# A change to a kernel

A Trainium2 kernel in raw Bass. Each change is traced through the code before it is run; then its result is given, and at the end why.

## The inputs

The reference program's inputs, by name, type and shape:

~~~text
x: float32 [16, 128, 128]
ctx_1024: float32 [16, 77, 128]
g_xattn: float32 [1]
g_ffn: float32 [1]
L0_xattn_Wq_c: float32 [128, 128]
L0_xattn_bq_c: float32 [128]
L0_xattn_Wk_s: float32 [128, 128]
L0_xattn_bk_s: float32 [128]
L0_xattn_Wv_s: float32 [128, 128]
L0_xattn_bv_s: float32 [128]
L0_xattn_Wq_s: float32 [128, 128]
L0_xattn_bq_s: float32 [128]
L0_xattn_Wk_c: float32 [128, 128]
L0_xattn_bk_c: float32 [128]
L0_xattn_Wv_c: float32 [128, 128]
L0_xattn_bv_c: float32 [128]
L0_xattn_Wg: float32 [128, 256]
L0_xattn_bg: float32 [128]
L0_ffn_gate_w: float32 [8, 128]
L0_ffn_gate_b: float32 [8]
L0_ffn_w0: float32 [8, 256, 128]
L0_ffn_b0: float32 [8, 256]
L0_ffn_w1: float32 [8, 256, 128]
L0_ffn_b1: float32 [8, 256]
L0_ffn_w2: float32 [8, 128, 256]
L0_ffn_b2: float32 [8, 128]
~~~

## The kernel

This version passes the check below. Parts that the changes do not touch are left out, as marked.

~~~python
from contextlib import ExitStack
import concourse.bass as bass
from concourse import mybir
F32 = mybir.dt.float32
F32R = mybir.dt.float32r
BF16 = mybir.dt.bfloat16
I32 = mybir.dt.int32
ALU = mybir.AluOpType
ACT = mybir.ActivationFunctionType
AX = mybir.AxisListType.X
B = 16
L = 128
D = 128
S = 77
E = 8
H = 256
G = 2
NG = B // G
NQ = NG // 2
T = B * L
SCALE = 1.0 / float(D) ** 0.5
EPS = 1e-5
# ... lines 23 to 25 left out
EARLY_G = 5
# ... lines 27 to 33 left out
ROW = D + 4
Y_ROWS = 2 * T + (E + IDLE) * L
NS = 8
PARTS = 4
# ... lines 38 to 40 left out
SETS = [(0, 2), (2, 8), (8, 16)]
# ... lines 42 to 44 left out
C_ID, C_IT, C_LT, C_UT, C_EXP, C_BASE, C_JS, C_LIST = 0, 128, 256, 384, 392, 400, 408, 408 + NBLK
# ... lines 46 to 49 left out
def flamingo_kernel(nc, x, ctx_in, ctx_T, wpack, w01, w2, b2, consts, dests, pads, out):
# ... lines 51 to 53 left out
    with stack:
        def sb(name, shape, dt=F32):
            return stack.enter_context(nc.sbuf_tensor(name, shape, dt))
        def sem(name):
            return stack.enter_context(nc.semaphore(name))
        x_res = sb("x_res", [128, B, D])
        c_in = sb("c_in", [S, B, D])
        cT = sb("cT", [128, B, S])
        pack = sb("pack", [128, N_PACK])
        cst = sb("cst", [128, N_CONST])
        dest = sb("dest", [128, B])
# ... lines 65 to 71 left out
        gate_wT, gate_bB = pack[:, o:o + E], pack[:, o + E:o + 2 * E]
        ident = cst[:, C_ID:C_ID + 128]
        interpT = cst[0:S, C_IT:C_IT + L]
        A1T = sb("A1T", [128, D])
        A2T = sb("A2T", [128, D])
        Wqk = sb("Wqk", [128, 2, D])
        shift = sb("shift", [128, 3, 2])
        AG1T = sb("AG1T", [128, D])
        AG2T = sb("AG2T", [128, D])
        vec = sb("vec", [128, 7])
        g1b, g2b, bth, tgx, tgf, half_p = (vec[:, i:i + 1] for i in range(6))
        lt16 = sb("lt16", [128, 128], BF16)
        one16 = sb("one16", [128, 128], BF16)
# ... lines 85 to 94 stand in the diff
        nb = sb("nb", [128, NG, 2 * G])
        rs = sb("rs", [128, NG, 2 * G])
        rcp = sb("rcp", [128, NG, 2 * G])
        P1 = sb("P1", [128, 2, G, 128])
        P2 = sb("P2", [S, 2, G, 128])
        PT = sb("PT", [128, 2, 2, G, 128])
        TT = sb("TT", [128, 2, 2, G * L])
        s2c = sb("s2c", [128, 2, G * L])
# ... lines 103 to 106 left out
        rows = sb("rows", [128, B, 2, ROW])
        x3T = sb("x3T", [128, 2, G * L])
        Q = 2 * G
        lg = sb("lg", [128, G, E])
        top = sb("top", [128, G, 8])
        idx = sb("idx", [128, G, 8], mybir.dt.uint32)
        gap = sb("gap", [128, NG, G, 2])
        lean = sb("lean", [128, NG, G, 2])
        late = sb("late", [128, G, 2])
        oh = sb("oh", [128, 2, G, E])
        hot = sb("hot", [128, NG + 1, G + 1, E], BF16)
        prod = sb("prod", [128, 2, G, E])
        pos = sb("pos", [128, NG, 2, G], I32)
# ... lines 120 to 136 left out
        yin = sb("yin", [128, 2, B, D])
# ... lines 138 to 146 left out
        bank = [stack.enter_context(nc.psum_tensor(f"bank{i}", [128, 512], F32)) for i in range(8)]
# ... lines 148 to 151 left out
        s_setup = sem("setup_memsets")
# ... lines 153 to 156 left out
        s_var1, s_rstd1, s_lnb, s_xln = sem("var1"), sem("rstd1"), sem("ln_shift"), sem("xln")
        s_tp, s_tT, s_g, s_gs, s_sc = sem("xc_transposed"), sem("xc_T_in_sbuf"), sem("G_made"), sem("G_in_sbuf"), sem("scores")
        s_nb, s_exp, s_prob = sem("neg_max"), sem("exps"), sem("probs")
        s_pt, s_ptc, s_t, s_tt = sem("probs_T"), sem("probs_T_in_sbuf"), sem("t_products"), sem("t_in_sbuf")
        s_gatep, s_mixp, s_th, s_gate, s_mix, s_mT, s_x2 = sem("gate_products"), sem("mix_products"), sem("gate_tanh"), sem("s2c_in_sbuf"), sem("mix"), sem("mix_T"), sem("x2")
        s_var2, s_rstd2, s_rows = sem("var2"), sem("rstd2"), sem("rows_ready")
        s_x3p, s_x3T, s_lg = sem("x3_transposed"), sem("x3T_in_sbuf"), sem("logits")
        s_cntg = sem("group_counts")
        s_copy = sem("rows_copied")
        s_lgr = sem("logits_read")
# ... lines 167 to 170 left out
        s_ecnt, s_etab, s_etabv, s_etable = sem("early_counts"), sem("early_table_products"), sem("early_table_steps"), sem("early_table_ready")
# ... lines 172 to 177 left out
        s_xb = [sem(f"block_in{b}") for b in range(NBLK)]
        s_wb = [sem(f"block_weights{b}") for b in range(NW)]
        s_f1, s_f2, s_f4, s_f5, s_f6, s_f9, s_f10 = (
            sem(n) for n in "blk_xT blk_xT_in_sbuf blk_h blk_silu blk_act blk_y blk_y_weighted".split())
        s_yr = sem("blk_y_biased")
        s_land = [sem(f"block_landed{b}") for b in range(NS)]
        s_ends = sem("ends_ready")
        s_yin = [sem(f"y_in{c}") for c in range(PARTS + 1)]
# ... lines 186 to 191 stand in the diff
                do(g)
        def once(do, now, *s):
            if now:
                do(*s)
        lg_ps = bank[7][:, 256:256 + G * E].rearrange("p (q e) -> p q e", q=G)
        rk_ps = bank[1][:, 416:416 + G * E]
        def four(table, engine, most):
            return nc.values_load_multi_w_load_instructions(
# ... lines 200 to 216 left out
        yv = ys[0:2 * T, :].rearrange("(s l b) d -> l s b d", s=2, b=B)
# ... lines 218 to 220 left out
        def _(sp):
            def load_x(n):
                b0, b1 = SETS[n]
                sp.dma_start(x_res[:, b0:b1, :], xv[:, b0:b1, :]).then_inc(s_x[n], 16)
# ... lines 225 to 229 left out
            sp.dma_start(cT[:, Q:B, :], ctx_T[:, Q:B, :]).then_inc(s_cT[1], 16)
            load_x(2)
            sp.dma_start(pack[:, N_FIRST:N_PACK], wpack[:, N_FIRST:N_PACK]).then_inc(s_pack2, 16)
            sp.dma_start(c_in[:, Q:B, :], cv[:, Q:B, :]).then_inc(s_c[1], 16)
# ... lines 234 to 260 left out
            sp.wait_ge(s_scat, 16 * 2 * G * EARLY_G)
# ... lines 262 to 273 left out
            sp.wait_ge(s_scat2, 16 * 2 * G * (NG - EARLY_G))
# ... lines 275 to 294 left out
            for c in range(PARTS):
                b0, b1 = c * B // PARTS, (c + 1) * B // PARTS
                sp.dma_start(yin[:, 1, b0:b1, :], yv[:, 1, b0:b1, :]).then_inc(s_yin[c], 16)
            for c in range(PARTS):
                b0, b1 = c * B // PARTS, (c + 1) * B // PARTS
                sp.wait_ge(s_fin, c + 1)
                sp.dma_start(ov[:, b0:b1, :], x_res[:, b0:b1, :]).then_inc(s_out, 16)
            for b in range(NS):
                sp.wait_ge(s_land[b], 16 * len(range(b, NBLK, NS)))
# ... lines 304 to 310 stand in the diff
            pool.memset(rs[:, :, :], 1.0).then_inc(s_setup, 1)
            pool.memset(e_i[:, :], 0).then_inc(s_setup, 1)
            pool.memset(r_i[:, :], 0).then_inc(s_setup, 1)
            pool.wait_ge(s_setup, 6)
# ... lines 315 to 325 stand in the diff
                        if g == 0:
                            pool.wait_ge(s_dst, 1)
                        pool.wait_ge(s_pos, g + 1)
                        pool.wait_ge(s_copy, g + 1)
                        pool.wait_ge(s_wts, g + 1)
                    pool.indirect_dma_start(
                        xs, bass.IndirectOffsetOnAxis(ap=pos[:, g, k, j:j + 1], axis=0),
                        rows[:, G * g + j, k, :], None).then_inc(s_scat if g < EARLY_G else s_scat2, 16)
                return scatter_batch
            pool.memset(pad[:, :, :], 0.0).then_inc(s_padz, 1)
            pool.wait_ge(s_pad, 16)
            pool.wait_ge(s_padz, 1)
            pool.tensor_copy(pad[:, :, D:D + 1].rearrange("p i a -> p (i a)"), pad_i[:, :]).then_inc(s_padm, 1)
            def SC(g):
# ... lines 340 to 351 stand in the diff
                pool.wait_ge(s_f10, j + 1)
                pool.indirect_dma_start(
                    ys, bass.IndirectOffsetOnAxis(ap=xb[:, j, D:D + 1].bitcast(I32), axis=0),
                    yb[:, j, :], None).then_inc(s_land[j % NS], 16)
        @block.scalar
        def _(act):
            act.dma_start(cst[:, :], consts).then_inc(s_cst, 16)
# ... lines 359 to 373 left out
            act.wait_ge(s_setup, 6)
            def Lap(g):
                act.wait_ge(s_lnb, 1 if g == 0 else 2 if g < 4 else 3)
                for j in range(G * g, G * g + G):
                    ins = act.activation(xln[:, j, :], x_res[:, j, :], ACT.Identity, bias=lnb[:, j:j + 1],
                                         scale=rstd[:, 0, j:j + 1])
# ... lines 380 to 385 left out
            def A2(g):
# ... lines 387 to 390 left out
            def A4(g):
# ... lines 392 to 394 left out
                for n, b in enumerate((g1b, g2b)):
                    ins = act.activation(Gs[:, n, g, :], bank[1][:, n * G * S:(n + 1) * G * S], ACT.Identity, bias=b)
                ins.then_inc(s_gs, 1)
            def B2(g):
# ... lines 399 to 402 left out
                for j in range(G):
                    act.activation(P1[:, p, j, 0:S], bank[2][:, j * S:j * S + S], ACT.Exp, bias=nb[:, g, j:j + 1],
                                   scale=-1.0, accum_out=rs[:, g, j:j + 1])
                for j in range(G):
                    ins = act.activation(P2[:, p, j, :], bank[2][0:S, 256 + j * L:256 + j * L + L], ACT.Exp,
                                         bias=nb[0:S, g, G + j:G + j + 1], scale=-1.0,
                                         accum_out=rs[0:S, g, G + j:G + j + 1])
                ins.then_inc(s_exp, 1)
            def B5(g):
# ... lines 412 to 416 left out
            def B7(g):
# ... lines 418 to 421 left out
            def C2t(g):
# ... lines 423 to 429 left out
            def C2s(g):
# ... lines 431 to 435 left out
            def Dcp(g):
                act.wait_ge(s_rows, g + 1)
                act.activation(rows[:, G * g:G * g + G, 1, 0:D], rows[:, G * g:G * g + G, 0, 0:D], ACT.Copy).then_inc(s_copy, 1)
            def D5(g):
                act.wait_ge(s_x3p, g + 1)
                if g >= 2:
                    act.wait_ge(s_lg, g - 1)
                act.activation(x3T[:, g % 2, :], bank[7][:, 0:256], ACT.Copy).then_inc(s_x3T, 1)
# ... lines 444 to 463 stand in the diff
            def F5(j):
                for h in range(2):
                    act.wait_ge(s_f4, 2 * j + h + 1)
                    act.activation(sl[:, j % 3, h * 128:h * 128 + 128], h_bank(j, h)[:, 128:256],
                                   ACT.Silu, bias=wb[:, j % NW, 2 * H + 2 + h:2 * H + 3 + h]).then_inc(s_f5, 1)
# ... lines 469 to 481 stand in the diff
        @block.vector
        def _(dve):
            def link(ins):
                did("link", ins)
                after("link")
            at = {}
            def did(name, ins, signal=s_v):
                counted[signal] = counted.get(signal, 0) + 1
                ins.then_inc(signal, 1)
                at[name] = (signal, counted[signal])
            counted = {}
            def after(name):
                dve.wait_ge(*at[name])
            def batches(g):
                return range(G * g, G * g + G)
            def LSt(n):
                b0, b1 = SETS[n]
                dve.wait_ge(s_x[n], 16)
                for j in range(b0, b1):
                    ins = dve.bn_stats(stat[:, 0, j, :], x_res[:, j, :])
                did(("stats1", n), ins)
# ... lines 503 to 511 stand in the diff
                dve.scalar_tensor_tensor(lnb[:, b0:b1], mv[:, 0, b0:b1, 0], -1.0, rstd[:, 0, b0:b1],
                                         ALU.mult, ALU.mult).then_inc(s_lnb, 1)
            def B1(g):
                dve.wait_ge(s_sc, g + 1)
                dve.tensor_reduce(nb[:, g, 0:G], bank[2][:, 0:G * S].rearrange("p (g s) -> p g s", g=G), AX, ALU.min)
                dve.tensor_reduce(nb[0:S, g, G:2 * G], bank[2][0:S, 256:512].rearrange("p (g s) -> p g s", g=G),
                                  AX, ALU.min).then_inc(s_nb, 1)
            def B3a(g):
                dve.wait_ge(s_exp, g + 1)
                did("inverse", dve.reciprocal(rcp[:, g, :], rs[:, g, :]))
# ... lines 522 to 532 stand in the diff
                did("dif", dve.scalar_tensor_tensor(dif[:, p, :], bank[5][:, 0:256], V["bv_s"], s2c[:, p, :],
                                                    ALU.add, ALU.subtract))
            def C3b(g):
                p = g % 2
                after("dif")
                dve.wait_ge(s_th, g + 1)
                did("gd", dve.scalar_tensor_tensor(gd[:, p, :], th[:, p, :], 1.0, dif[:, p, :], ALU.add, ALU.mult))
            def C3c(g):
                p = g % 2
                after("gd")
                if g >= 2:
                    dve.wait_ge(s_mT, g - 1)
                dve.scalar_tensor_tensor(mix[:, p, :], gd[:, p, :], 0.5, s2c[:, p, :],
                                         ALU.mult, ALU.add).then_inc(s_mix, 1)
            def C5(g):
                dve.wait_ge(s_mT, g + 1)
                xg = x_res[:, G * g:G * g + G, :].rearrange("p b d -> p (b d)")
                did(("x2", g), dve.scalar_tensor_tensor(xg, bank[6][:, 256:512], tgx, xg, ALU.mult, ALU.add), s_x2)
            def Dst(g):
                after(("x2", g))
                for j in batches(g):
                    ins = dve.bn_stats(stat[:, 1, j, :], x_res[:, j, :])
                did("stats2", ins)
            def Dag(g):
# ... lines 557 to 567 stand in the diff
                    ins = dve.tensor_scalar(rows[:, j, 0, 0:D], x_res[:, j, :], mv[:, 1, j, 0:1],
                                            rstd[:, 1, j:j + 1], ALU.subtract, ALU.mult)
# ... lines 570 to 580 stand in the diff
                return v.rearrange("p (b a) -> p b a", a=1).to_broadcast([128, G, 2])
            def Rmax(g):
                after("logits")
                for j in range(G):
                    ins = dve.max(top[:, j, :], lg[:, j, :])
                did("largest", ins)
            def Ridx(g):
                after("largest")
                for j in range(G):
                    ins = dve.max_index(idx[:, j, :], top[:, j, :], lg[:, j, :])
                did("index", ins)
            def Roh(g):
                after("index")
                chosen = idx[:, :, 0:2].rearrange("p j (k a) -> p k j a", a=1).to_broadcast([128, 2, G, E])
                experts = cst[:, C_EXP:C_EXP + E].rearrange("p (a b e) -> p a b e", a=1, b=1).to_broadcast([128, 2, G, E])
                did("onehot", dve.tensor_tensor(oh[:, :, :, :], experts, chosen, ALU.is_equal))
            def Rlate(g):
                did("late", dve.tensor_tensor(late[:, :, :], idx[:, :, 0:2], other(idx), ALU.is_gt))
            def Rdest(g):
                after("late")
                dve.scalar_tensor_tensor(rows[:, G * g:G * g + G, :, D:D + 1].bitcast(I32).rearrange("p b k a -> p b (k a)"),
                                         late[:, :, :], float(T), both_choices(dest[:, G * g:G * g + G]),
                                         ALU.mult, ALU.add)
            def Rboth(g):
                after("onehot")
                did("both", dve.tensor_tensor(hot[:, g, 0:G, :], oh[:, 0, :, :], oh[:, 1, :, :], ALU.add), s_oh)
            def Rcount(g):
                after("both")
                after("counts")
                with nc.allow_low_precision(reason="whole numbers below 256"):
                    did("counts", dve.tensor_reduce(hot[:, g + 1, G, :], hot[:, g, :, :].rearrange("p q e -> p e q"),
                                                    AX, ALU.add), s_cntg)
            def Rplace(g):
                dve.wait_ge(s_rank, g + 1)
                ranks = rk_ps.rearrange("p (a x) -> p a x", a=1).to_broadcast([128, 2, G * E])
                did("place", dve.tensor_tensor(prod[:, :, :, :].rearrange("p k q e -> p k (q e)"),
                                               oh[:, :, :, :].rearrange("p k q e -> p k (q e)"), ranks, ALU.mult), s_rkr)
            def Rpos(g):
                after("place")
                with nc.allow_low_precision(reason="whole numbers below 2**24, summed in float32"):
                    dve.tensor_reduce(pos[:, g, :, :], prod[:, :, :, :], AX, ALU.add).then_inc(s_pos, 1)
            def Wgap(g):
                after("largest")
                dve.tensor_tensor(gap[:, g, :, :], top[:, :, 0:2], other(top), ALU.subtract).then_inc(s_gap, 1)
            def Wrows(g):
# ... lines 626 to 628 left out
                dve.tensor_scalar(rows[:, G * g:G * g + G, :, D + 1:D + 2].rearrange("p b k a -> p b (k a)"),
                                  lean[:, g, :, :], half_p, half_p, ALU.mult, ALU.add).then_inc(s_wts, 1)
            dve.wait_ge(s_setup, 6)
            def centre_weights():
                dve.wait_ge(s_pack, 16)
                link(dve.tensor_reduce(shift[:, 0, :], pack[:, 0:2 * D].rearrange("p (w d) -> p w d", w=2), AX, ALU.add))
                link(dve.tensor_tensor(shift[:, 1, :], pack[:, FIRST_W * D:FIRST_W * D + 2], shift[:, 0, :], ALU.subtract))
                link(dve.tensor_scalar(shift[:, 2, :], shift[:, 1, :], 1.0 / D, None, ALU.mult))
# ... lines 637 to 642 stand in the diff
                dve.wait_ge(s_dest, 16)
                for k in range(2):
                    ins = dve.memset(rows[:, :, k, D + 2:ROW], 0.0)
                ins.then_inc(s_dst, 1)
            def early_counts():
                dve.wait_ge(s_ecnt, 1)
                link(dve.tensor_scalar(full_i[:, :], bank[0][0:E, 128:129], 1.0 / L, -0.498, ALU.mult, ALU.add))
                dve.tensor_scalar(full[:, :], full_i[:, :], cst[0:E, C_LIST:C_LIST + 1], None, ALU.subtract).then_inc(s_etabv, 1)
            def early_experts():
                dve.wait_ge(s_etab, 1)
                dve.wait_ge(s_etabv, 1)
                dve.tensor_scalar(taken[:, 0:1], bank[0][0:E, 129:130], float(K), None, ALU.min)
                link(dve.tensor_tensor(taken[:, 1:2], bank[0][0:E, 129:130], full[:, :], ALU.subtract))
                dve.scalar_tensor_tensor(taken[:, 2:3], taken[:, 1:2], float(K), taken[:, 0:1], ALU.min, ALU.subtract)
                dve.tensor_scalar(cmp_e[:, :], cst[0:E, C_JS:C_JS + K], taken[:, 0:1], None, ALU.is_ge).then_inc(s_etabv, 1)
            def early_rows():
# ... lines 659 to 701 stand in the diff
                link(dve.tensor_scalar(nbk_i[:, :], bank[1][0:E, 0:1], 1.0 / L, (L - 1.0) / L - 0.498, ALU.mult, ALU.add))
                dve.scalar_tensor_tensor(nbk[:, :], nbk_i[:, :], cst[0:E, C_LIST:C_LIST + 1], taken[:, 2:3],
                                         ALU.subtract, ALU.add).then_inc(s_tabv, 1)
            def table_experts():
                dve.wait_ge(s_tab, 1)
                dve.wait_ge(s_tabv, 1)
                dve.tensor_copy(bcum_row[:, :], bank[1][0:1, 100:100 + E])
                dve.tensor_copy(bcum[:, :], bank[1][0:E, 1:2])
# ... lines 710 to 713 left out
            def table_rows():
                dve.wait_ge(s_tab, 2)
                dve.tensor_scalar(e_i[:, K:NBLK], bank[1][0:1, 16:16 + REST], E - 1.0, None, ALU.min)
                dve.tensor_scalar(r_i[:, K:NBLK], bank[1][0:1, 16 + REST:16 + 2 * REST], -float(L), None,
                                  ALU.mult).then_inc(s_table, 1)
            def table_ends():
                for part, e in enumerate((E - 2, E - 1)):
                    ins = dve.tensor_scalar(ends[:, part, :], cst[0:1, C_SEM:C_SEM + NS], bcum_row[:, e:e + 1], None, ALU.add)
                link(ins)
                link(dve.tensor_scalar(ends_n[:, :, :], ends[:, :, :], 1.0 / NS, (NS - 1.0) / NS - 0.498, ALU.mult, ALU.add))
                dve.tensor_scalar(ends_i[:, :].rearrange("p (a b) -> p a b", a=2), ends_n[:, :, :], 16.0, None,
                                  ALU.mult).then_inc(s_ends, 1)
# ... lines 726 to 730 left out
            def F6(j):
                for h in range(2):
                    dve.wait_ge(s_f5, 2 * j + h + 1)
                    dve.scalar_tensor_tensor(aT[:, j % 3, h * 128:h * 128 + 128],
                                             h_bank(j, h)[:, 0:128],
                                             wb[:, j % NW, 2 * H + h:2 * H + h + 1],
                                             sl[:, j % 3, h * 128:h * 128 + 128], ALU.add, ALU.mult).then_inc(s_f6, 1)
            def F10a(j):
                b2e = b2_B[:, bass.ds(expert[j], 1), :].rearrange("p a d -> p (a d)")
                dve.wait_ge(s_f9, j + 1)
                dve.tensor_tensor(yr[:, j % 2, :], bank[6 + j % 2][:, 0:D], b2e, ALU.add).then_inc(s_yr, 1)
            def F10b(j):
                dve.wait_ge(s_yr, j + 1)
# ... lines 744 to 764 stand in the diff
                stage(F10a, k - 2)
                stage(F6, k)
                stage(F10b, k - 2)
                once(table_experts, k == 1)
                once(table_rows, k == 3)
                once(table_ends, k == 5)
            dve.wait_ge(s_yin[PARTS], 16)
            for c in range(PARTS):
                b0, b1 = c * B // PARTS, (c + 1) * B // PARTS
                ins = dve.tensor_tensor(x_res[:, b0:b1, :], x_res[:, b0:b1, :], yin[:, 0, b0:b1, :], ALU.add)
                did(("early", c), ins)
            for c in range(PARTS):
                b0, b1 = c * B // PARTS, (c + 1) * B // PARTS
                after(("early", c))
                dve.wait_ge(s_yin[c], 16)
                dve.tensor_tensor(x_res[:, b0:b1, :], x_res[:, b0:b1, :], yin[:, 1, b0:b1, :], ALU.add).then_inc(s_fin, 1)
        @block.tensor
        def _(pe):
            def idle_products(n, b=7):
                for _ in range(n):
                    pe.matmul(bank[b][:, 0:128], one16[:, :], one16[:, :], start=True, stop=True)
            pe.wait_ge(s_one, 1)
            idle_products(60)
            pe.wait_ge(s_cen, 1)
            Wq2, Wk2 = Wqk[:, 0, :], Wqk[:, 1, :]
            pe.matmul(bank[4][:, 0:D], W["Wk_s"], Wq2, start=True, stop=True)
            pe.matmul(bank[4][:, D:2 * D], W["Wq_s"], Wk2, start=True, stop=True).then_inc(s_fold, 1)
# ... lines 792 to 798 stand in the diff
                pe.matmul(bank[5][:, D:2 * D], W["Wv_c"], W["WgT_2"], start=True, stop=True)
                pe.matmul(bank[6][:, 0:1], W["WgT_1"], V["bv_s"], start=True, stop=False)
                pe.matmul(bank[6][:, 0:1], W["WgT_2"], V["bv_c"], start=False, stop=False)
                pe.matmul(bank[6][:, 0:1], ident, V["bg"], start=False, stop=True).then_inc(s_fold, 1)
            def A1(g):
                if g == 0:
                    pe.wait_ge(s_cst, 16)
# ... lines 806 to 808 left out
                for j in range(G):
                    ins = pe.transpose(bank[0][:, j * L:j * L + L], xln[:, G * g + j, :], ident)
                ins.then_inc(s_tp, 1)
            def A3(g):
# ... lines 813 to 818 left out
                pe.matmul(bank[1][:, 0:G * S], A1T[:, :], cTg, start=True, stop=True)
                pe.matmul(bank[1][:, G * S:2 * G * S], A2T[:, :], cTg, start=True, stop=True).then_inc(s_g, 1)
            def A5(g):
# ... lines 822 to 828 left out
                for j in range(G):
                    pe.matmul(bank[2][:, j * S:j * S + S], tT[:, p, j * L:j * L + L], Gs[:, 0, g, j * S:j * S + S],
                              start=True, stop=True)
                for j in range(G):
                    ins = pe.matmul(bank[2][0:S, 256 + j * L:256 + j * L + L], Gs[:, 1, g, j * S:j * S + S],
                                    tT[:, p, j * L:j * L + L], start=True, stop=True)
                ins.then_inc(s_sc, 1)
            def B4(g):
                p = g % 2
                pe.wait_ge(s_prob, g + 1)
                if g >= 1:
                    pe.wait_ge(s_ptc, g)
                for j in range(G):
                    pe.transpose(bank[3][:, j * L:j * L + L], P1[:, p, j, :], ident)
                for j in range(G):
                    ins = pe.matmul(bank[3][:, 256 + j * L:256 + j * L + L], P2[:, p, j, :], interpT, start=True, stop=True)
                ins.then_inc(s_pt, 1)
            def B6(g):
# ... lines 847 to 851 left out
                for j in range(G):
                    pe.matmul(bank[4][:, j * L:j * L + L], c_in[:, G * g + j, :], PT[0:S, p, 0, j, :], start=True, stop=True)
# ... lines 854 to 857 left out
            def C1a(g):
# ... lines 859 to 862 left out
                if g >= 1:
                    pe.wait_ge(s_x2, g)
# ... lines 865 to 872 left out
                    pe.wait_ge(s_mix, g)
                pe.matmul(bank[5][:, 0:256], W["WvT_s"], TT[:, p, 0, :], start=True, stop=True)
                pe.matmul(bank[5][:, 256:512], W["WvT_c"], TT[:, p, 1, :], start=True, stop=True).then_inc(s_mixp, 1)
            def C4(g):
                p = g % 2
                pe.wait_ge(s_mix, g + 1)
                for j in range(G):
# ... lines 880 to 897 stand in the diff
                    pe.wait_ge(s_gs, NG)
                pe.wait_ge(s_oh, g + 1)
                if g == 0:
                    pe.wait_ge(s_dst, 1)
                else:
                    pe.wait_ge(s_cntg, g)
                    pe.wait_ge(s_rkr, g)
                R = rk_ps.rearrange("p (q e) -> p q e", q=G)
                pe.matmul(R, one16[:, :], hot[:, g, G:G + 1, :].to_broadcast([128, G, E]),
                          start=True, stop=False, skip_group_check=True)
                for j in range(G - 1):
                    pe.matmul(R[:, j + 1:G, :], one16[:, :], hot[:, g, j:j + 1, :].to_broadcast([128, G - 1 - j, E]),
                              start=False, stop=False, skip_group_check=True)
                pe.matmul(R, lt16[:, :], hot[:, g, 0:G, :], start=False, stop=True, skip_group_check=True).then_inc(s_rank, 1)
            def early_count_products():
                pe.wait_ge(s_cntg, EARLY_G)
                pe.wait_ge(s_tT, NG)
                pe.matmul(bank[0][0:E, 128:129], hot[:, EARLY_G, G, :], one16[:, 0:1], start=True, stop=True).then_inc(s_ecnt, 1)
# ... lines 916 to 928 left out
                pe.matmul(bank[1][0:E, 1:2], cst[0:E, C_UT:C_UT + E], nbk[:, :], start=True, stop=True)
                pe.matmul(bank[1][0:1, 100:100 + E], nbk[:, :], cst[0:E, C_UT:C_UT + E], start=True, stop=True).then_inc(s_tab, 1)
            def table_products():
                pe.wait_ge(s_tabv, 2)
                pe.matmul(bank[1][0:1, 16:16 + REST], ones[0:E, 0:1], cmp[:, :], start=True, stop=True)
                at = bank[1][0:1, 16 + REST:16 + 2 * REST]
                pe.matmul(at, ones[0:1, 0:1], cst[0:1, C_NJS:C_NJS + REST], start=True, stop=False)
# ... lines 936 to 957 stand in the diff
            pe.wait_ge(s_etable, 1)
            expert = [None] * NTAB
            def load_expert(j):
                if j == K:
                    pe.wait_ge(s_table, 1)
                if j % 4 == 0:
                    expert[j:j + 4] = four(e_i[0:1, j:j + 4], mybir.EngineType.PE, E - 1)
            def F1(j):
# ... lines 966 to 968 left out
                pe.transpose(bank[0][:, 0:128], xb[:, j, 0:D], ident).then_inc(s_f1, 1)
# ... lines 970 to 986 left out
                    pe.wait_ge(s_f6, 2 * j + h + 1)
                    ins = pe.matmul(bank[6 + j % 2][:, 0:D], aT[:, j % 3, h * 128:h * 128 + 128],
                                    w2_f[:, e, h, :].rearrange("p a n -> p (a n)"), start=(h == 0), stop=(h == 1))
                ins.then_inc(s_f9, 1)
            def counts():
                pe.wait_ge(s_cntg, NG)
                pe.wait_ge(s_rkr, NG)
# ... lines 994 to 1008 stand in the diff
                stage(F9, k - 1)
                stage(F1, k + 3)
                once(sums, k == 0)
                once(table_products, k == 2)
                stage(load_expert, k)
def kernel(**inputs):
    import numpy as np
# ... lines 1016 to 1030 left out
    w01 = np.concatenate([a["L0_ffn_w0"].transpose(0, 2, 1), a["L0_ffn_w1"].transpose(0, 2, 1)]
                         + [a["L0_ffn_" + n].reshape(E, 2, 128).transpose(0, 2, 1) for n in ("b0", "b1")], axis=2)
# ... lines 1033 to 1035 left out
    at = np.clip((np.arange(L, dtype=f) + f(0.5)) * f(S / L) - f(0.5), f(0), f(S - 1))
    lo = np.floor(at).astype(np.int32)
    w = at - lo.astype(f)
    for i in range(L):
        consts[lo[i], C_IT + i] += f(1) - w[i]
        consts[min(lo[i] + 1, S - 1), C_IT + i] += w[i]
# ... lines 1042 to 1050 left out
    dests = (np.arange(128)[:, None] * B + np.arange(B)[None, :]).astype(f)
# ... lines 1052 to 1060 left out
    out = nc.dram_tensor("out", (B, L, D), F32, kind="ExternalOutput").ap()
# ... lines 1062 to 1064 left out
~~~

## The check

Each version is built for the chip and then run in the instruction-level simulator with its race detector on. The run must end, and the outputs must be finite and agree with the reference within bounds. A version can fail by a data race, a semaphore race, a deadlock, NaN or inf, wrong values, a read of memory that it has not written, or a refusal by the build. The simulator fills memory that was never written with NaN and refuses most reads of bytes that still belong to an earlier tile.

## Change 1, to the kernel above

~~~diff
--- before.py
+++ after.py
@@ -85,10 +85,10 @@
         ones = sb("ones", [128, 8])
         stat = sb("stat", [128, 2, B, 6])
         mv = sb("mv", [128, 2, B, 2])
-        var = sb("var", [128, 2, B])
         rstd = sb("rstd", [128, 2, B])
         lnb = sb("lnb", [128, B])
-        halfn = sb("halfn", [128, B // 2])
+        mean_w = sb("mean_w", [128, 128])
+        gate_c = sb("gate_c", [128, E])
         xln = sb("xln", [128, B, D])
         tT = sb("tT", [128, 2, G * L])
         Gs = sb("Gs", [128, 2, NG, G * S])
@@ -186,6 +186,7 @@
         s_fin, s_out = sem("final_rows"), sem("stored")
         s_gap, s_lean, s_wts = sem("logit_gaps"), sem("gap_tanh"), sem("choice_weights")
         s_v = sem("vector_step")
+        s_gmean, s_gatec = sem("gate_means"), sem("gate_centred")
         s_a = sem("scalar_step")
         def step(do, g):
             if 0 <= g < NG:
@@ -304,7 +305,7 @@
             sp.wait_ge(s_out, 16 * PARTS)
         @block.gpsimd
         def _(pool):
-            pool.memset(halfn[:, :], -0.5).then_inc(s_setup, 1)
+            pool.memset(mean_w[:, :], -1.0 / D).then_inc(s_setup, 1)
             pool.memset(one16[:, :], 1.0).then_inc(s_one, 1)
             pool.memset(ones[:, :], 1.0).then_inc(s_setup, 1)
             pool.memset(P1[:, :, :, S:128], 0.0).then_inc(s_setup, 1)
@@ -315,11 +316,11 @@
             def Lpw(n):
                 b0, b1 = SETS[n]
                 pool.wait_ge(s_var1, n + 1)
-                pool.tensor_tensor(rstd[:, 0, b0:b1], var[:, 0, b0:b1], halfn[:, 0:b1 - b0], ALU.pow).then_inc(s_rstd1, 1)
+                pool.tensor_scalar(rstd[:, 0, b0:b1], mv[:, 0, b0:b1, 1], EPS, -0.5, ALU.add, ALU.pow).then_inc(s_rstd1, 1)
             def Dpw(g):
                 pool.wait_ge(s_var2, g + 1)
-                pool.tensor_tensor(rstd[:, 1, G * g:G * g + G], var[:, 1, G * g:G * g + G], halfn[:, 0:G],
-                                   ALU.pow).then_inc(s_rstd2, 1)
+                pool.tensor_scalar(rstd[:, 1, G * g:G * g + G], mv[:, 1, G * g:G * g + G, 1], EPS, -0.5,
+                                   ALU.add, ALU.pow).then_inc(s_rstd2, 1)
             def scatter_row(j, k):
                 def scatter_batch(g):
                     if (j, k) == (0, 0):
@@ -340,12 +341,12 @@
                 for j in range(G):
                     for k in range(2):
                         scatter_row(j, k)(g)
-            for i in range(13):
-                once(Lpw, i == 0, 0)
-                once(Lpw, i == 2, 2)
-                step(SC, i - 5)
-                step(Dpw, i - 3)
-                once(Lpw, i == 0, 1)
+            Lpw(0)
+            Lpw(1)
+            Lpw(2)
+            for i in range(NG + 2):
+                step(SC, i - 2)
+                step(Dpw, i)
             for j in range(NBLK):
                 if j >= NS:
                     pool.wait_ge(s_land[j % NS], 16 * (j // NS))
@@ -444,20 +445,20 @@
             def Wth(g):
                 act.wait_ge(s_gap, g + 1)
                 act.activation(lean[:, g, :, :], gap[:, g, :, :], ACT.Tanh, scale=0.5).then_inc(s_lean, 1)
-            for i in range(NG + 3):
-                step(B7, i - 3)
-                step(B2, i - 2)
-                step(A4, 2 * i - 2)
-                step(Wth, i - 5)
-                step(C2s, i - 3)
-                step(A2, i - 1)
-                step(C2t, i - 3)
+            for i in range(NG + 2):
                 step(A4, 2 * i - 1)
-                step(D5, i - 4)
-                step(B5, i - 2)
+                step(Lap, i)
+                step(Wth, i - 4)
+                step(B7, i - 2)
+                step(B2, i - 1)
+                step(A4, 2 * i)
+                step(C2s, i - 2)
+                step(D5, i - 3)
                 once(copy_gate, i == 2)
                 step(Dcp, i - 4)
-                step(Lap, i)
+                step(A2, i)
+                step(C2t, i - 2)
+                step(B5, i - 1)
             def F2(j):
                 act.wait_ge(s_f1, j + 1)
                 act.activation(xT[:, j % 2, :], bank[0][:, 0:128], ACT.Copy).then_inc(s_f2, 1)
@@ -469,13 +470,14 @@
             last = NG - 1
             act.preload_act_table(ACT.Silu)
             Wth(last - 1)
+            D5(last)
+            Dcp(last - 1)
             F2(0)
-            D5(last)
+            Wth(last)
+            F2(1)
             Dcp(last)
-            F2(1)
             F5(0)
             F2(2)
-            Wth(last)
             for k in range(0, NBLK):
                 stage(F5, k + 1)
                 stage(F2, k + 3)
@@ -503,9 +505,7 @@
                 after(("stats1", n))
                 for j in range(b0, b1):
                     ins = dve.bn_aggr(mv[:, 0, j, :], stat[:, 0, j, :])
-                did(("mean_var1", n), ins)
-                after(("mean_var1", n))
-                dve.tensor_scalar(var[:, 0, b0:b1], mv[:, 0, b0:b1, 1], EPS, None, ALU.add).then_inc(s_var1, 1)
+                ins.then_inc(s_var1, 1)
             def Lnb(n):
                 b0, b1 = SETS[n]
                 dve.wait_ge(s_rstd1, n + 1)
@@ -522,11 +522,11 @@
             def B3b(g):
                 p = g % 2
                 after("inverse")
-                for j in range(G):
-                    dve.tensor_scalar(P1[:, p, j, 0:S], P1[:, p, j, 0:S], rcp[:, g, j:j + 1], None, ALU.mult)
-                for j in range(G):
-                    ins = dve.tensor_scalar(P2[:, p, j, :], P2[:, p, j, :], rcp[0:S, g, G + j:G + j + 1], None, ALU.mult)
-                ins.then_inc(s_prob, 1)
+                dve.tensor_tensor(P1[:, p, :, 0:S], P1[:, p, :, 0:S],
+                                  rcp[:, g, 0:G].rearrange("p (j a) -> p j a", a=1).to_broadcast([128, G, S]), ALU.mult)
+                dve.tensor_tensor(P2[:, p, :, :], P2[:, p, :, :],
+                                  rcp[0:S, g, G:2 * G].rearrange("p (j a) -> p j a", a=1).to_broadcast([S, G, L]),
+                                  ALU.mult).then_inc(s_prob, 1)
             def C3a(g):
                 p = g % 2
                 dve.wait_ge(s_gate, g + 1)
@@ -557,11 +557,7 @@
                 after("stats2")
                 for j in batches(g):
                     ins = dve.bn_aggr(mv[:, 1, j, :], stat[:, 1, j, :])
-                did("mean_var2", ins)
-            def Dva(g):
-                after("mean_var2")
-                dve.tensor_scalar(var[:, 1, G * g:G * g + G], mv[:, 1, G * g:G * g + G, 1], EPS, None,
-                                  ALU.add).then_inc(s_var2, 1)
+                ins.then_inc(s_var2, 1)
             def Dap(g):
                 dve.wait_ge(s_rstd2, g + 1)
                 for j in batches(g):
@@ -570,11 +566,13 @@
                 ins.then_inc(s_rows, 1)
             def batch_spread(v):
                 return v.rearrange("p (q a) -> p q a", a=1).to_broadcast([128, G, E])
-            def expert_row(v):
-                return v.rearrange("p (a e) -> p a e", a=1).to_broadcast([128, G, E])
             def Rlog(g):
                 dve.wait_ge(s_lg, g + 1)
-                did("logits", dve.tensor_tensor(lg[:, :, :], lg_ps, expert_row(gate_bB), ALU.add), s_lgr)
+                dve.wait_ge(s_rstd2, g + 1)
+                for j in range(G):
+                    ins = dve.scalar_tensor_tensor(lg[:, j, :], lg_ps[:, j, :], rstd[:, 1, G * g + j:G * g + j + 1], gate_bB,
+                                                   ALU.mult, ALU.add)
+                did("logits", ins, s_lgr)
             def other(v):
                 return v[:, :, 1::-1]
             def both_choices(v):
@@ -637,6 +635,9 @@
                 for n, w in enumerate(("Wq_c", "Wk_c")):
                     ins = dve.tensor_scalar(Wqk[:, n, :], W[w], shift[:, 2, n:n + 1], -SCALE, ALU.add, ALU.mult)
                 ins.then_inc(s_cen, 1)
+            def centre_gate():
+                dve.wait_ge(s_gmean, 1)
+                dve.tensor_tensor(gate_c[:, :], gate_wT, bank[7][:, 320:320 + E], ALU.add).then_inc(s_gatec, 1)
             def set_destinations():
                 dve.wait_ge(s_cst, 16)
                 did("counts", dve.tensor_copy(hot[:, 0, G, :], cst[:, C_BASE:C_BASE + E]))
@@ -659,43 +660,42 @@
                 dve.wait_ge(s_etab, 2)
                 dve.tensor_scalar(e_i[:, 0:K], bank[0][0:1, 144:144 + K], E - 1.0, None, ALU.min)
                 dve.tensor_scalar(r_i[:, 0:K], bank[0][0:1, 144 + K:144 + 2 * K], float(L), None, ALU.mult).then_inc(s_etable, 1)
-            for i in range(NG + 3):
-                once(LSt, i == 0, 0)
-                if i == 0:
-                    centre_weights()
+            LSt(0)
+            centre_weights()
+            Lnb(0)
+            LSt(1)
+            for i in range(1, NG + 2):
+                once(early_experts, i == EARLY_G + 4)
+                step(C3a, i - 3)
+                step(Rlog, i - 4)
+                once(early_rows, i == EARLY_G + 4)
+                step(Rmax, i - 4)
+                step(C3b, i - 3)
+                step(Ridx, i - 4)
+                once(LSt, i == 2, 2)
+                step(Wgap, i - 4)
+                step(C3c, i - 3)
+                step(Roh, i - 4)
+                step(B1, i - 1)
+                step(Rboth, i - 4)
+                step(Dap, i - 4)
+                step(C5, i - 3)
+                step(Rcount, i - 4)
+                once(Lnb, i == 1, 1)
+                once(Lnb, i == 2, 2)
                 if i == 1:
+                    centre_gate()
                     set_destinations()
-                once(early_counts, i == EARLY_G + 4)
-                step(B3b, i - 2)
-                once(Lnb, i == 0, 0)
-                step(Rpos, i - 5)
-                once(early_experts, i == EARLY_G + 4)
-                step(Dap, i - 4)
-                step(C3a, i - 3)
-                once(LSt, i == 2, 2)
-                step(C3b, i - 3)
-                step(C3c, i - 3)
-                once(early_rows, i == EARLY_G + 4)
-                once(LSt, i == 0, 1)
-                step(B1, i - 1)
-                step(Rlog, i - 4)
-                step(Rmax, i - 4)
-                step(Ridx, i - 4)
-                step(C5, i - 3)
-                step(Wgap, i - 4)
-                step(Roh, i - 4)
+                step(Rlate, i - 4)
                 step(Dst, i - 3)
-                once(Lnb, i == 3, 2)
-                step(Rboth, i - 4)
-                step(Rcount, i - 4)
-                step(Rlate, i - 4)
+                step(Rplace, i - 4)
+                step(Rdest, i - 4)
                 step(Dag, i - 3)
-                step(Rdest, i - 4)
-                step(Dva, i - 3)
+                step(Wrows, i - 4)
                 step(B3a, i - 1)
-                once(Lnb, i == 0, 1)
-                step(Rplace, i - 4)
-                step(Wrows, i - 4)
+                step(Rpos, i - 4)
+                once(early_counts, i == EARLY_G + 3)
+                step(B3b, i - 1)
             def table_counts():
                 dve.wait_ge(s_cnt, 1)
                 dve.tensor_copy(end_i[:, :], bank[1][0:1, 8:8 + E]).then_inc(s_end, 1)
@@ -744,21 +744,20 @@
                 dve.tensor_scalar(yb[:, j, :], yr[:, j % 2, :], xb[:, j, D + 1:D + 2], None,
                                   ALU.mult).then_inc(s_f10, 1)
             last = NG - 1
-            Rpos(last - 1)
-            Dap(last)
             Rlog(last)
             Rmax(last)
             Ridx(last)
             Wgap(last)
             Roh(last)
             Rboth(last)
+            Dap(last)
             Rcount(last)
             Rlate(last)
+            Rplace(last)
             Rdest(last)
-            F6(0)
-            Rplace(last)
             Wrows(last)
             Rpos(last)
+            F6(0)
             table_counts()
             for k in range(1, NBLK + 2):
                 stage(load_expert, k - 1)
@@ -792,7 +791,9 @@
             for i, (a, b) in enumerate(((Wq2, V["bk_s"]), (Wk2, V["bq_s"]))):
                 ins = pe.matmul(bank[2][:, i:i + 1], a, b, start=True, stop=True)
             ins.then_inc(s_fold, 1)
-            idle_products(16)
+            pe.wait_ge(s_setup, 6)
+            pe.matmul(bank[7][:, 320:320 + E], mean_w[:, :], gate_wT, start=True, stop=True).then_inc(s_gmean, 1)
+            idle_products(16, 6)
             def fold_gate():
                 pe.wait_ge(s_pack2, 16)
                 pe.matmul(bank[5][:, 0:D], W["Wv_s"], W["WgT_1"], start=True, stop=True)
@@ -880,18 +881,20 @@
                     ins = pe.transpose(bank[6][:, 256 + j * L:256 + j * L + L], mix[:, p, j * L:j * L + L], ident)
                 ins.then_inc(s_mT, 1)
             def D4(g):
-                pe.wait_ge(s_rows, g + 1)
+                pe.wait_ge(s_x2, g + 1)
+                if g == 0:
+                    pe.wait_ge(s_gatec, 1)
                 if g >= 1:
                     pe.wait_ge(s_x3T, g)
                     pe.wait_ge(s_lgr, g)
                 for j in range(G):
-                    ins = pe.transpose(bank[7][:, j * L:j * L + L], rows[:, G * g + j, 0, 0:D], ident)
+                    ins = pe.transpose(bank[7][:, j * L:j * L + L], x_res[:, G * g + j, :], ident)
                 ins.then_inc(s_x3p, 1)
             def D6(g):
                 p = g % 2
                 pe.wait_ge(s_x3T, g + 1)
                 for j in range(G):
-                    ins = pe.matmul(lg_ps[:, j, :], x3T[:, p, j * L:j * L + L], gate_wT, start=True, stop=True)
+                    ins = pe.matmul(lg_ps[:, j, :], x3T[:, p, j * L:j * L + L], gate_c[:, :], start=True, stop=True)
                 ins.then_inc(s_lg, 1)
             def R2(g):
                 if g == 0:
@@ -936,22 +939,22 @@
                 pe.matmul(at, cst[0:E, C_STEP + 1:C_STEP + 2], cmp[:, :], start=False, stop=False)
                 pe.matmul(at, nbk[:, :], cmp[:, :], start=False, stop=False)
                 pe.matmul(at, taken[:, 2:3], chosen_e[:, :], start=False, stop=True).then_inc(s_tab, 1)
-            for i in range(NG + 3):
+            for i in range(NG + 2):
                 once(fold_gate, i == 2)
                 once(early_count_products, i == EARLY_G + 4)
-                step(R2, i - 5)
+                step(D4, i - 4)
                 step(C1a, i - 3)
+                step(A3, 2 * i - 1)
+                once(idle_products, i == 2, 16, 6)
                 once(early_sums, i == EARLY_G + 4)
-                step(A3, 2 * i - 1)
-                once(idle_products, i == 2, 16)
+                step(D6, i - 4)
                 step(B4, i - 2)
-                step(D4, i - 4)
+                once(idle_products, i == 1, 16, 6)
+                step(A5, i - 1)
                 once(early_table_products, i == EARLY_G + 4)
-                once(idle_products, i == 1, 16)
-                step(A5, i - 1)
-                step(D6, i - 4)
                 step(B6, i - 2)
                 step(C4, i - 3)
+                step(R2, i - 4)
                 step(A1, i)
                 step(A3, 2 * i)
                 step(C1b, i - 2)
@@ -994,15 +997,13 @@
                 pe.matmul(bank[1][0:E, 0:1], hot[:, NG, G, :], one16[:, 0:1], start=True, stop=True)
                 pe.matmul(bank[1][0:1, 8:8 + E], one16[:, 0:1], hot[:, NG, G, :], start=True, stop=True).then_inc(s_cnt, 1)
             last = NG - 1
-            idle_products(12, 2)
-            R2(last - 1)
+            D4(last)
+            D6(last)
             F1(0)
-            D4(last)
             F1(1)
-            D6(last)
             F4(0)
+            R2(last)
             F1(2)
-            R2(last)
             counts()
             for k in range(0, NBLK + 1):
                 stage(F4, k + 1)
~~~

### Trace

1. The hunks, in order.
- Buffers: `var` and `halfn` go; `mean_w` [128,128] and `gate_c` [128,E] arrive.
- Semaphores: `s_gmean` and `s_gatec` are new.
- Pool: the `halfn` memset becomes `mean_w`; `Lpw` and `Dpw` become add/pow `tensor_scalar` on `mv`; the Pool loop is reordered.
- ACT: the loop is shortened to `NG + 2`, with A2, B7, B2, Wth, C2s, C2t, D5, B5 and the even A4 calls one trip earlier; the tail is reordered.
- DVE: `LSt` and `Dag` increment `s_var1` and `s_var2` directly; `Dva` goes; B3b uses broadcasts; Rlog scales by rstd; `centre_gate` is new; the loop and tail are reordered.
- PE: a product goes into bank 7 columns 320:328; idle products move to bank 6; D4 transposes `x_res`; D6 uses `gate_c`; the loop and tail are reordered.

2. Space. `mean_w` adds 512 bytes and `gate_c` 32, while `var` (128) and `halfn` (32) leave. Growth is 384 bytes per partition, and the total cannot be formed from the printed lines.

3. `s_setup`. One memset increment is replaced by one other, so `wait_ge(s_setup, 6)` keeps its count. PE now waits for it before reading `mean_w`, and `pack` is already ordered through `s_cen`. This closes.

4. Algebra of the gate. `mean_w` is -1/D everywhere, so the product gives minus the column mean of `gate_wT`. `gate_c` is therefore W - mean(W). Then rstd * x·gate_c equals ((x-mean)*rstd)·W, and the bias is added in Rlog. Rlog waits for `s_rstd2`, which covers the `rstd` read. D6 reads `gate_c` after D4(0) waited for `s_gatec`. The values are right.

5. Does `s_var1` still mean finished statistics? The last `bn_aggr` of a set increments it, and DVE is strict FIFO. `Lnb(n)` reads `mv` after `s_rstd1`, which follows `s_var1`. Dap and Rlog follow `s_rstd2` likewise. Pool operands are SBUF only, which is legal. This closes.

6. B3b. `P1[:, p, :, 0:S]` is [128,2,77] against an `rcp` slice broadcast to the same shape; `P2[:, p, :, :]` is [77,2,128] against `[S, G, L]`. Both read SBUF from partition 0, and `after("inverse")` covers `rcp`. This closes.

7. Bank 7. DVE reads columns 320:328 after `s_gmean`. The next idle products use bank 6, and D4(0) waits for `s_gatec`. No PE write meets that read.

8. Bank 6 at PE trip i=2. `fold_gate` writes `bank[6][:, 0:1]` (the bias for the gate). Later in the same trip `once(idle_products, i == 2, 16, 6)` writes `bank[6][:, 0:128]` with `start=True`. Who reads column 0, and when? The evident reader is `copy_gate`, whose body is left out. It is called on ACT at i=2, so its position must be traced.

9. ACT trip i=2 reads: A4(3), Lap(2), B7(0), B2(1), A4(4), C2s(0), `copy_gate`, A2(2), C2t(0), B5(1). In the old loop, trip 2 had no B7 and no C2s: both were `i - 3`, so `copy_gate` preceded B7(0) and C2s(0). Now both precede it. B7(0) consumes B6(0), issued on PE after the idle products of trip 2. MATMULs complete in program order, as the Trainium skill's TensorE page states, so column 0 would hold 128 from the ones product before `copy_gate` reads it. That is ordered but wrong data, if execution gets that far.

10. Does ACT get past C2s(0)? C2s fills `s2c` and feeds `s_gate` ("s2c_in_sbuf"), on which C3a waits. Its source is the second half of bank 5, written by C1b: `pe.matmul(bank[5][:, 256:512], W["WvT_c"], ...).then_inc(s_mixp, 1)`. So C2s(0) needs `s_mixp` = 1, which comes from C1b(0) at the end of PE trip 2.

11. What must C1b(0) wait for? `fold_gate` put the folded gate weights into bank 5, columns 0:256, at the start of trip 2, and `copy_gate` must take them to `AG1T` and `AG2T`. C1b(0) overwrites `bank[5][:, 0:256]`. The passing schedule has C1b(0) in the same PE trip as `fold_gate`, so it must be held until `copy_gate` is done. Two forms are possible: an explicit wait for g = 0, or order through TT(0), since B7(0) used to follow `copy_gate` on ACT's FIFO. The lines at the head of C1b are left out. The gap from 865 to 872 holds two gate products, a `def`, `p`, the TT wait and the `if g >= 1:` header, which leaves room for a two-line guard on g = 0.

12. With the explicit wait: PE C1b(0) waits for `copy_gate`; ACT reaches `copy_gate` only after C2s(0); C2s(0) waits for `s_mixp` 1; that increment is on C1b(0). No other instruction increments `s_mixp`, so the cycle never opens. DVE then starves on `s_gate`, and SP never reaches its wait for final rows.

13. Without the explicit wait: B7(0) gives TT(0), C1b(0) overwrites bank 5, C2s(0) passes, and `copy_gate` then copies mix products as gate weights. It also copies the 128 of step 8. The PE writes are ordered before the ACT reads by `s_mixp`, so between these accesses this form gives wrong values and not a race. Either form fails on every schedule.

14. Remaining ACT order. C2t(0) at trip 2 needs C1a(0), first of the real work in PE trip 3. PE trip 2 needs A4(3), B5(0), Lap(2) and B7(0), all earlier on ACT than C2t(0). B5(1) is needed by B6(1) in PE trip 3, after C1a(0). No second cycle appears there.

15. DVE and PE late trips. At i=4 DVE does Rlog(0) before Dap(0). D4(0) and D6(0) are in PE trip 4 and depend on `s_gatec` from DVE trip 1, on x2(0) from DVE trip 3 and on D5(0), whose ACT trip is 3. Pool `Dpw(0)` needs `s_var2` 1 from Dag(0) in trip 3. R2(0) at PE trip 4 needs `s_oh` from the same DVE trip, and Rplace(0) follows it. This closes. C5(g) writes `x_res` of the group that D4(g) reads, and D4(g) waits for `s_x2`.

16. Weighing. The deciding fact is that C2s(0) now stands before `copy_gate` on ACT while bank 5 carries both the folded weights and the mix products. If C1b(0) guards its overwrite directly, the kernel hangs; if it leaned on `s_tt`, the gate weights and bias are garbage. The spare lines in C1b favour the guard. The forecast is a deadlock between ACT and PE in trip 2, with wrong values as the alternative.

Verdict before the run: it deadlocks (chance of passing: 7 in 100).

### Result

The version was refused by the build.

~~~text
AssertionError: tensor_scalar on nc.gpsimd: op0=add and op1=pow must each be one of bypass, add, subtract, mult, max, min, is_equal, is_gt, is_ge, is_le, is_lt, the Pool engine's TENSOR_SCALAR op set (neuron-cc: NCC_IXCG966 "Instruction engine check failed (Pool)"; a bit-vector op pair is a Vector-engine-only form there, NCC_IBIR766). not_equal and the bit-vector ops run on nc.vector.tensor_scalar; divide, pow, mod and abs_max on neither engine's tensor_scalar
  line 1063, in kernel: flamingo_kernel(nc, *args, out)
  line 306, in flamingo_kernel: @block.gpsimd
  line 344, in _: Lpw(0)
  line 319, in Lpw: pool.tensor_scalar(rstd[:, 0, b0:b1], mv[:, 0, b0:b1, 1], EPS, -0.5, ALU.add, ALU.pow).then_inc(s_rstd1, 1)
~~~

## Trying a fix

The message refuses `pool.tensor_scalar` with op0 add and op1 pow at line 319, reached from `Lpw(0)` at 344. `Dpw` holds the same pair. The kernel before used `pow` in a Pool `tensor_tensor`, so a repair adds `EPS` into `rstd` on Pool, waits, and raises it to `halfn`; `var` and the DVE step stay gone. Later faults: steps 9 to 13 show `copy_gate` after `C2s(0)`; it moves before `B7(0)`. Step 8's products likely overwrite the gate bias; bank 4 is free until `B6(0)`. With NG = 8, `range(NG + 2)` ends at i = 9, so `i - 3` stops at 6: PE and DVE omit C1a, C4 and C3a to Dag for group 7, and D4 and Rlog for group 6. They need `NG + 3`.

~~~diff
--- before.py
+++ after.py
@@ -88,4 +88,5 @@
         rstd = sb("rstd", [128, 2, B])
         lnb = sb("lnb", [128, B])
+        halfn = sb("halfn", [128, B // 2])
         mean_w = sb("mean_w", [128, 128])
         gate_c = sb("gate_c", [128, E])
@@ -188,4 +189,5 @@
         s_v = sem("vector_step")
         s_gmean, s_gatec = sem("gate_means"), sem("gate_centred")
+        s_pow = sem("pow_inputs")
         s_a = sem("scalar_step")
         def step(do, g):
@@ -306,4 +308,5 @@
         @block.gpsimd
         def _(pool):
+            pool.memset(halfn[:, :], -0.5).then_inc(s_pow, 1)
             pool.memset(mean_w[:, :], -1.0 / D).then_inc(s_setup, 1)
             pool.memset(one16[:, :], 1.0).then_inc(s_one, 1)
@@ -317,9 +320,14 @@
                 b0, b1 = SETS[n]
                 pool.wait_ge(s_var1, n + 1)
-                pool.tensor_scalar(rstd[:, 0, b0:b1], mv[:, 0, b0:b1, 1], EPS, -0.5, ALU.add, ALU.pow).then_inc(s_rstd1, 1)
+                pool.tensor_scalar(rstd[:, 0, b0:b1], mv[:, 0, b0:b1, 1], EPS, None, ALU.add).then_inc(s_pow, 1)
+                pool.wait_ge(s_pow, n + 2)
+                pool.tensor_tensor(rstd[:, 0, b0:b1], rstd[:, 0, b0:b1], halfn[:, 0:b1 - b0], ALU.pow).then_inc(s_rstd1, 1)
             def Dpw(g):
                 pool.wait_ge(s_var2, g + 1)
-                pool.tensor_scalar(rstd[:, 1, G * g:G * g + G], mv[:, 1, G * g:G * g + G, 1], EPS, -0.5,
-                                   ALU.add, ALU.pow).then_inc(s_rstd2, 1)
+                pool.tensor_scalar(rstd[:, 1, G * g:G * g + G], mv[:, 1, G * g:G * g + G, 1], EPS, None,
+                                   ALU.add).then_inc(s_pow, 1)
+                pool.wait_ge(s_pow, len(SETS) + g + 2)
+                pool.tensor_tensor(rstd[:, 1, G * g:G * g + G], rstd[:, 1, G * g:G * g + G], halfn[:, 0:G],
+                                   ALU.pow).then_inc(s_rstd2, 1)
             def scatter_row(j, k):
                 def scatter_batch(g):
@@ -450,4 +458,5 @@
                 step(Lap, i)
                 step(Wth, i - 4)
+                once(copy_gate, i == 2)
                 step(B7, i - 2)
                 step(B2, i - 1)
@@ -455,5 +464,4 @@
                 step(C2s, i - 2)
                 step(D5, i - 3)
-                once(copy_gate, i == 2)
                 step(Dcp, i - 4)
                 step(A2, i)
@@ -665,5 +673,5 @@
             Lnb(0)
             LSt(1)
-            for i in range(1, NG + 2):
+            for i in range(1, NG + 3):
                 once(early_experts, i == EARLY_G + 4)
                 step(C3a, i - 3)
@@ -940,5 +948,5 @@
                 pe.matmul(at, nbk[:, :], cmp[:, :], start=False, stop=False)
                 pe.matmul(at, taken[:, 2:3], chosen_e[:, :], start=False, stop=True).then_inc(s_tab, 1)
-            for i in range(NG + 2):
+            for i in range(NG + 3):
                 once(fold_gate, i == 2)
                 once(early_count_products, i == EARLY_G + 4)
@@ -946,5 +954,5 @@
                 step(C1a, i - 3)
                 step(A3, 2 * i - 1)
-                once(idle_products, i == 2, 16, 6)
+                once(idle_products, i == 2, 16, 4)
                 once(early_sums, i == EARLY_G + 4)
                 step(D6, i - 4)
~~~

The Pool operations then keep to accepted forms. `s_pow` counts one memset, three `Lpw` additions and eight `Dpw` additions, and the waits match. `halfn` costs 32 bytes again. `fold_gate` precedes `A3(3)`, so the moved copy adds no cycle, and the longer loops meet the tails without a missing or repeated group. Left-out guards, the place of `gate_wT` in the two `pack` loads, and reuse of buffers under the new order remain the risks; a pass is somewhat more likely than not. Chance of passing: 58 in 100.

The patched version passed the check.

The run confirms that the patched version builds and passes the check; it was not run on a chip. The split into `add` and `pow` cures the refusal and keeps the DVE additions and `var` out, giving up the removal of `halfn`. The `NG + 3` bounds, the moved `copy_gate` and the change to bank 4 were not tested alone. That bank 4 is free until `B6(0)`, and where `copy_gate` reads, are guesses at left-out lines.

## Why change 1 failed

The rule comes from the build's message: a Pool `tensor_scalar` takes only listed ops. It is checked while the Pool program is built, before any semaphore or order is tried. The kernel before the change was protected by computing the power in a `tensor_tensor`, with the exponent in a tensor of its own; the patched version returns to that instruction, so the build accepts it.

On a chip. The build refuses this version, so no program exists and nothing reaches a chip.

The trace in hindsight. Step 5 went wrong: "Pool operands are SBUF only, which is legal" tested the memory but not the ops. The diff replaces one opcode by another and removes `halfn`, which existed only to feed the power as a tensor; that was the sign to check the op set.

Steps 8 to 13 describe a further fault, likely real but never run: the build refused the version first, and the patched version mends it together with the rest. Step 16's choice of a hang over wrong values rested on unseen lines, and the run gave neither.

Step 15 closed the late trips without running the last one. The DVE loop stops before `C5(7)`, so `s_x2` never reaches 8, for which `D4(last)` waits. The tails call only `last` for D4, D6 and Rlog, so nothing makes up for the skipped group 6. Step 1 had already missed this: it names the shortening to `NG + 2` for ACT alone and calls the DVE and PE loops only reordered.

To carry over. When a change gives an instruction new ALU ops or moves a computation to another instruction or engine, check each op against the set allowed for that instruction on that engine. When a loop bound or an offset changes, work out the last group that each `step` reaches, and whether the tail supplies the groups after it.
